# A change to a kernel

A Trainium2 kernel in raw Bass. Each change is traced through the code before it is run; then its result is given, and at the end why.

## The inputs

From the reference program:

~~~python
kernel_name = 'mk_gnn_resnorm_d1_gnn_r64_f66c49'
_drawn_inputs = setup_inputs
def setup_inputs(seed: int=0):
    np.random.seed(seed)
    _w = jnp.asarray
    def _rec_inputs():
        import jax
        import jax.numpy as jnp
        _gk = jax.random.key(seed)
        x = -0.000202 + 1 * jax.random.normal(jax.random.fold_in(_gk, 1), (100000, 128), jnp.float32)
        src = jax.random.randint(jax.random.fold_in(_gk, 2), (25000,), 0, 100000, jnp.int32)
        dst = jax.random.randint(jax.random.fold_in(_gk, 3), (25000,), 0, 100000, jnp.int32)
        _o = jnp.argsort(dst, stable=True)
        src = src[_o]
        dst = dst[_o]
        return (x, src, dst)
    x, src, dst = _rec_inputs()
    def _L0_gnn_setup():
        import jax, jax.numpy as jnp
        import numpy as np
        N_NODES = 50000
        N_EDGES = 12500
        H = 128
        T = 2
        key = jax.random.key(seed)
        ks = jax.random.split(key, 8)
        s = 0.05
        return {'h': jax.random.normal(ks[0], (N_NODES, H), jnp.float32), 'edges': jax.random.randint(ks[1], (N_EDGES, 2), 0, N_NODES, jnp.int64), 'W_msg': jax.random.normal(ks[2], (T, 2 * H, 2 * H), jnp.float32) * s, 'b_msg': jax.random.normal(ks[3], (T, 2 * H), jnp.float32) * s, 'W_ih': jax.random.normal(ks[4], (T, 3 * H, 2 * H), jnp.float32) * s, 'W_hh': jax.random.normal(ks[5], (T, 3 * H, H), jnp.float32) * s, 'b_ih': jax.random.normal(ks[6], (T, 3 * H), jnp.float32) * s, 'b_hh': jax.random.normal(ks[7], (T, 3 * H), jnp.float32) * s}
    _L0_gnn_all = _L0_gnn_setup()
    _L0_gnn_in = {k: v for k, v in _L0_gnn_all.items() if k in ('W_msg', 'b_msg', 'W_ih', 'W_hh', 'b_ih', 'b_hh')}
    del _L0_gnn_all
    return {'x': x, 'src': src, 'dst': dst, 'L0_gnn_W_msg': _L0_gnn_in['W_msg'], 'L0_gnn_b_msg': _L0_gnn_in['b_msg'], 'L0_gnn_W_ih': _L0_gnn_in['W_ih'], 'L0_gnn_W_hh': _L0_gnn_in['W_hh'], 'L0_gnn_b_ih': _L0_gnn_in['b_ih'], 'L0_gnn_b_hh': _L0_gnn_in['b_hh']}
def setup_inputs(seed=0):
    import zlib
    import numpy as np
    out = dict(_drawn_inputs(seed))
    spreads = {}
    factors = {'L0_gnn_b_msg': 6.613, 'L0_gnn_b_ih': 5.745, 'L0_gnn_b_hh': 8.0}
    for name, (base, spread) in spreads.items():
        noise = np.random.default_rng([zlib.crc32(name.encode()), seed]).standard_normal(out[name].shape)
        drawn = base * np.exp(spread * noise) if base else spread * noise
        out[name] = jnp.asarray(drawn.astype(out[name].dtype))
    for name, factor in factors.items():
        out[name] = (out[name] * factor).astype(out[name].dtype)
    return out
~~~

## The kernel

This version passes the check below. Parts that the changes do not touch are left out, as marked.

~~~python
from contextlib import ExitStack
import concourse.bass as bass
from concourse import mybir
P = 128
TILES = 4
SLOTS = P * TILES
RING = 4
SUB = 8
LN_RING = 8
QUAD = 4
UNIT = 3
UNITS_1 = 24
OUT_LAG = 8
FIRST = 2
SKIP = float(1 << 20)
EPS = 1e-5
ROUND = float(3 << 22)
F32 = mybir.dt.float32
F16 = mybir.dt.float16
BF16 = mybir.dt.bfloat16
I32 = mybir.dt.int32
ALU = mybir.AluOpType
ACT = mybir.ActivationFunctionType
def build(nc, x, src, dst, W_msg, b_msg, W_ih, W_hh, b_ih, b_hh, out):
    N, H = x.shape
    E = src.shape[0]
    assert H == P and W_msg.shape[0] == 2
    NB = -(-E // SLOTS)
    NT = NB * TILES
    EP = NB * SLOTS
    LAST = NB - 1
    FULL, REM = divmod(E, P)
    C1 = NT - P
    assert FULL == NT - 1 and 1 < REM < P - 1 and 0 < C1 < P and N < (1 << 17)
    SUBS = -(-N // (P * SUB))
    TAIL_P = (N - (SUBS - 1) * P * SUB) // SUB
    assert SUBS == 2 * NB and (SUBS - 1) * P * SUB + TAIL_P * SUB == N and 0 < TAIL_P < P
    QUADS = SUBS // QUAD
    assert SUBS - QUADS * QUAD == 2
    ROOT_STEPS = 12
    GUESS = float(0x5f3759df - (1 << 30) - (1 << 22))
    UNITS = -(-NT // UNIT)
    BATCH = 4
    BATCH_BLOCKS = BATCH * UNIT // TILES
    assert BATCH_BLOCKS * TILES == BATCH * UNIT
    UNIT_STEP = [10 + u * 37 // UNITS_1 for u in range(UNITS_1)] + [NB + u for u in range(UNITS - UNITS_1)]
    UNIT_OF = {g: u for u, g in enumerate(UNIT_STEP)}
    assert len(UNIT_OF) == UNITS and UNIT_STEP[UNITS_1 - 1] < NB - 1 and UNIT_STEP[-1] < 2 * NB - 6
    ctx = ExitStack()
    with ctx:
        def sb(name, shape, dt=F32):
            return ctx.enter_context(nc.sbuf_tensor(name, shape, dt))
        def ps(name):
            return ctx.enter_context(nc.psum_tensor(name, [P, SLOTS], F32))
        def sem(name):
            return ctx.enter_context(nc.semaphore(name))
        def sems(name, n):
            return [sem(f"{name}{k}") for k in range(n)]
        table = nc.dram_tensor("h_rows", [2 * EP, P], F32, kind="Internal").ap()
        xd_spill = nc.dram_tensor("xd_spill", [NB, P, SLOTS], F32, kind="Internal").ap()
        rows_d = nc.dram_tensor("rows_d", [3, EP], BF16, kind="Internal").ap()
        deg_d = nc.dram_tensor("deg_d", [1, EP], F32, kind="Internal").ap()
        srcf_d = nc.dram_tensor("srcf_d", [1, EP], F32, kind="Internal").ap()
        h1 = sb("h1", [P, EP])
        srcbuf = [sb(f"srcbuf{k}", [P, SLOTS]) for k in range(RING)]
        dstbuf = [sb(f"dstbuf{k}", [P, SLOTS]) for k in range(RING)]
        aT = [sb(f"aT{k}", [P, SLOTS]) for k in range(2)]
        dhT = [sb(f"dhT{k}", [P, SLOTS]) for k in range(2)]
        hT = [sb(f"hT{k}", [P, SLOTS]) for k in range(2)]
        rn = sb("rn", [P, SLOTS])
        zz = sb("zz", [P, SLOTS])
        dd = sb("dd", [P, SLOTS])
        same = [sb(f"same{k}", [P, SLOTS], BF16) for k in range(2)]
        degl = [sb(f"degl{k}", [6, SLOTS], BF16) for k in range(3)]
        deg_rep = [sb(f"deg_rep{k}", [P, SLOTS]) for k in range(2)]
        rows = sb("rows", [P, SLOTS])
        lnbuf = [sb(f"lnbuf{k}", [P, SUB, P]) for k in range(LN_RING)]
        WA = [sb(f"WA{t}", [P, 3 * P]) for t in range(2)]
        WD = [sb(f"WD{t}", [P, 3 * P]) for t in range(2)]
        WH = [sb(f"WH{t}", [P, 3 * P]) for t in range(2)]
        WB = [sb(f"WB{t}", [6, 3 * P], BF16) for t in range(2)]
        bias = [sb(f"bias{t}", [P, 4]) for t in range(2)]
# ... lines 83 to 102 left out
        psS, psD, psR, psZ, psN, psI, psH, psV = (ps(n) for n in ("psS", "psD", "psR", "psZ", "psN", "psI", "psH", "psV"))
        off = [12 * SLOTS]
        def over_h1(cols, dt=F32):
            a = h1[:, off[0]:off[0] + cols]
            off[0] += cols
            return a if dt is F32 else a.bitcast(dt)
# ... lines 109 to 152 left out
        deg_out = sem("deg_out")
# ... lines 154 to 170 left out
        degl_in = sems("degl_in", 3)
        deg_in = sems("deg_in", 2)
        xd_in = sems("xd_in", RING)
        srcbc_in = sems("srcbc_in", 2)
        src_turned = sem("src_turned")
        dst_turned = sem("dst_turned")
# ... lines 177 to 187 left out
        tanh_done = sem("tanh_done")
        diff_done = sem("diff_done")
        zd_done = sem("zd_done")
        updated = sem("updated")
        back_done = sem("back_done")
        rows_ready = sem("rows_ready")
        rows_out = sem("rows_out")
        ln_in = sems("ln_in", LN_RING)
        ln_out = sems("ln_out", LN_RING)
        ln_bn = sem("ln_bn")
        ln_chain = sem("ln_chain")
        ln_coef = sem("ln_coef")
        ln_done = sem("ln_done")
        above_ready = sem("above_ready")
        found = sem("found")
# ... lines 203 to 210 left out
        f_done = sem("f_done")
        final_out = sems("final_out", RING)
        block = ctx.enter_context(nc.Block())
        def cols(b):
            return slice(b * SLOTS, (b + 1) * SLOTS)
        def tcol(t):
            return slice(t * P, (t + 1) * P)
        def sub_rows(ap, s):
            a = s * P * SUB
            return ap[a:min(N, a + P * SUB), :].rearrange("(p r) f -> p r f", r=SUB)
        def sub_p(s):
            return TAIL_P if s == SUBS - 1 else P
        def unit_tiles(u):
            return range(u * UNIT, min(NT, (u + 1) * UNIT))
        def rank(c):
            return P if c == 0 else C1
        def table_rows(half, b):
            a = half * EP + b * SLOTS
            return table[a:a + SLOTS, :].rearrange("(p t) f -> p (t f)", t=TILES)
        @block.sync
        def _(sp):
            with nc.allow_non_contiguous_dma(reason="the first indices, one per partition"):
                for k, a in enumerate((src, dst)):
                    sp.dma_start(first_idx[:, k, :],
                                 a[0:FIRST * SLOTS].rearrange("(t p) -> p t", p=P)).then_inc(fast_in, 16)
            def whole_rows(k, a, start, t0, t1):
                c, p0, p1 = (0, t0, t1) if t1 <= P else (1, t0 - P, t1 - P)
                sp.dma_start(raw_idx[k][p0:p1, c * P:(c + 1) * P],
                             a[start:start + (t1 - t0) * P].rearrange("(t p) -> t p", p=P)).then_inc(lists_in, 16)
            def part_row(k, a, start, n, t, p0):
                c, t = divmod(t, P)
                sp.dma_start(raw_idx[k][t:t + 1, c * P + p0:c * P + p0 + n],
                             a[start:start + n].rearrange("(a n) -> a n", a=1)).then_inc(lists_in, 16)
            sp.wait_ge(pads_set, 1)
            for k, a, o in ((0, dst, 0), (1, dst, 1), (2, src, 0), (3, dst, -1)):
# ... lines 246 to 251 left out
                part_row(k, a, FULL * P + o, REM - o, FULL, 0)
            def row_load(g):
                b, k, d = g % NB, g % 2, g % 3
                if g >= 2:
                    sp.wait_ge(scan_a, g - 1)
                    if g - 2 < NB:
                        sp.wait_ge(scanned, g - 1)
                sp.dma_start(same[k][:, :], rows_d[0:1, cols(b)].broadcast_to([P, SLOTS])).then_inc(same_in[k], 16)
                if g >= 3:
                    sp.wait_ge(z_done, g - 2)
                for r in (1, 2):
                    sp.dma_start(degl[d][3 * (r - 1):3 * r, :],
                                 rows_d[r:r + 1, cols(b)].broadcast_to([3, SLOTS])).then_inc(degl_in[d], 16)
            def deg_load(b):
                k = b % 2
                if b >= 2:
                    sp.wait_ge(scanned, NB + b - 1)
                sp.dma_start(deg_rep[k][:, :], deg_d[:, cols(b)].broadcast_to([P, SLOTS])).then_inc(deg_in[k], 16)
            def src_load(u):
                k, t = u % 2, unit_tiles(u)
                n = len(t) * P
                if u >= 2:
                    sp.wait_ge(above_ready, u - 1)
                sp.dma_start(src_bc[k][:, 0:n], srcf_d[:, t[0] * P:t[0] * P + n].broadcast_to([P, n]))\
                  .then_inc(srcbc_in[k], 16)
            def ln_load(s):
                k = s % LN_RING
                if s >= LN_RING:
                    sp.wait_ge(ln_out[k], s // LN_RING * 16)
                sp.dma_start(lnbuf[k][0:sub_p(s)], sub_rows(x, s)).then_inc(ln_in[k], 16)
            def ln_store(s):
                k = s % LN_RING
                sp.wait_ge(ln_done, s + 1)
                sp.dma_start(sub_rows(out, s), lnbuf[k][0:sub_p(s)]).then_inc(ln_out[k], 16)
            def spill(b):
                k = b % RING
                sp.wait_ge(src_in[k], (b // RING + 1) * 16 * TILES)
                sp.dma_start(table_rows(1, b), srcbuf[k][:, :]).then_inc(src_spilled[k], 16)
                sp.wait_ge(dst_in[k], (b // RING + 1) * 16 * TILES)
                sp.dma_start(xd_spill[b], dstbuf[k][:, :]).then_inc(dst_spilled[k], 16)
            def rows_store(b):
                sp.wait_ge(rows_ready, b + 1)
                sp.dma_start(table_rows(0, b), rows[:, :]).then_inc(rows_out, 16)
            sp.wait_ge(deg_ready, 1)
            for k, t in enumerate((b_same, b_hi, b_lo)):
                sp.dma_start(rows_d[k, 0:P * P].rearrange("(t p) -> t p", p=P), t[:, 0:P]).then_inc(deg_out, 16)
                sp.dma_start(rows_d[k, P * P:EP].rearrange("(t p) -> t p", p=P),
                             t[0:C1, P:2 * P]).then_inc(deg_out, 16)
            sp.wait_ge(deg_out, 6 * 16)
            row_load(0)
            row_load(1)
            spill(0)
            for s in range(2):
                ln_load(s)
            for f, d, done in ((f_deg, deg_d, deg_out), (f_idx[2], srcf_d, srcf_out)):
                sp.dma_start(d[0, 0:P * P].rearrange("(t p) -> t p", p=P), f[:, 0:P]).then_inc(done, 16)
                sp.dma_start(d[0, P * P:EP].rearrange("(t p) -> t p", p=P), f[0:C1, P:2 * P]).then_inc(done, 16)
            sp.wait_ge(srcf_out, 2 * 16)
            src_load(0)
            src_load(1)
            for b in range(NB + 2):
                if 2 <= b:
                    rows_store(b - 2)
                if b + 2 < NB + 2:
                    row_load(b + 2)
                if b + 1 < NB:
                    spill(b + 1)
                if b < NB and b in UNIT_OF and UNIT_OF[b] + 2 < UNITS:
                    src_load(UNIT_OF[b] + 2)
                if 2 * b + 2 < SUBS:
                    ln_load(2 * b + 2)
                if b >= 2:
                    ln_store(2 * b - 4)
                if 2 * b + 3 < SUBS:
                    ln_load(2 * b + 3)
                if b >= 2:
                    ln_store(2 * b - 3)
                if b == NB - 1:
                    sp.wait_ge(deg_out, 8 * 16)
                    deg_load(0)
                    deg_load(1)
            def xd_load(b):
                k = b % RING
                if b < RING:
                    sp.wait_ge(dst_spilled[k], (LAST - k) // RING * 16 + 16)
                    sp.wait_ge(dst_turned, NB)
                else:
                    sp.wait_ge(y_done, b - RING + 1)
                sp.dma_start(dstbuf[k][:, :], xd_spill[b]).then_inc(xd_in[k], 16)
            xd_load(0)
            xd_load(1)
            for b in range(NB):
                if b + 2 < NB:
                    row_load(NB + b + 2)
                    deg_load(b + 2)
                    xd_load(b + 2)
                u = UNIT_OF.get(NB + b)
                if u is not None and u + 2 < UNITS:
                    src_load(u + 2)
        @block.gpsimd
        def _(pool):
            nc.gpsimd.memset(idw[:, :], 0.0).then_inc(consts, 1)
            pool.wait_ge(consts, 1)
            nc.gpsimd.affine_select(out=ident, in_=ident, compare_op=ALU.not_equal, fill=1.0,
                                    base=0, pattern=[[-1, P]], channel_multiplier=1).then_inc(consts, 1)
            nc.gpsimd.iota(own_i.rearrange("p (b t) -> p b t", t=TILES), pattern=[[SLOTS, NB], [1, TILES]], base=EP,
                           channel_multiplier=TILES).then_inc(own_set, 1)
            def gather(buf, rows_of, index, done):
                for t in range(TILES):
                    nc.gpsimd.indirect_dma_start(
                        out=buf[:, tcol(t)], out_offset=None, in_=rows_of,
                        in_offset=bass.IndirectOffsetOnAxis(ap=index(t), axis=0)).then_inc(done, 16)
            pool.wait_ge(fast_in, 2 * 16)
            for b in range(NB):
                k = b % RING
                if b == FIRST:
                    pool.wait_ge(idx_ready, 1)
                if b >= RING:
                    pool.wait_ge(src_turned, b - RING + 1)
                    pool.wait_ge(src_spilled[k], b // RING * 16)
                I, o = (first_idx, b * TILES) if b < FIRST else (idx, b * TILES)
                gather(srcbuf[k], x, lambda t: I[:, 0, o + t:o + t + 1], src_in[k])
                if b >= RING:
                    pool.wait_ge(dst_turned, b - RING + 1)
                    pool.wait_ge(dst_spilled[k], b // RING * 16)
                gather(dstbuf[k], x, lambda t: I[:, 1, o + t:o + t + 1], dst_in[k])
            def gather_2(b):
                g = NB + b
                k = g % RING
                pool.wait_ge(pos_ready, b // BATCH_BLOCKS + 1)
                pool.wait_ge(src_turned, g - RING + 1)
                if b < RING:
                    pool.wait_ge(src_spilled[k], g // RING * 16)
                gather(srcbuf[k], table, lambda t: pos[:, b * TILES + t:b * TILES + t + 1], src_in[k])
            def scatter(b):
                pool.wait_ge(f_done, b + 1)
                for t in range(TILES):
                    c = b * TILES + t
                    nc.gpsimd.indirect_dma_start(
                        out=out, out_offset=bass.IndirectOffsetOnAxis(ap=idx[:, 2, c:c + 1], axis=0),
                        in_=h1[:, tcol(c)], in_offset=None, bounds_check=N - 1, oob_is_err=False,
                    ).then_inc(final_out[b % RING], 16)
            for k in range(RING):
                pool.wait_ge(src_spilled[k], (LAST - k) // RING * 16 + 16)
            pool.wait_ge(rows_out, NB * 16)
            for b in range(NB):
                gather_2(b)
                if b == OUT_LAG:
                    for k in range(LN_RING):
                        pool.wait_ge(ln_out[k], (SUBS - 1 - k) // LN_RING * 16 + 16)
                if b >= OUT_LAG:
                    scatter(b - OUT_LAG)
            for b in range(NB - OUT_LAG, NB):
                scatter(b)
            for k in range(RING):
                pool.wait_ge(final_out[k], ((LAST - k) // RING + 1) * 16 * TILES)
        @block.tensor
        def _(pe):
            pe.wait_ge(consts, 2)
            def turn_ih(t, c, to):
                for o, g in enumerate((2, 0, 1)):
                    last = nc.tensor.transpose(to[:, o * P:(o + 1) * P], wih_sb[t][:, g, c * P:(c + 1) * P], ident)
                last.then_inc(w_turned, 1)
            def turn_hh(t, to):
                for g in range(3):
                    last = nc.tensor.transpose(to[:, g * P:(g + 1) * P], whh_sb[t][:, g, :], ident)
                last.then_inc(w_turned, 1)
# ... lines 419 to 501 left out
                nc.tensor.matmul(psZ[:, :], WH[t][:, P:2 * P], h, start=False, stop=False)
                nc.tensor.matmul(psZ[:, :], WA[t][:, z_], aT[v][:, :], start=False, stop=False)
                nc.tensor.matmul(psZ[:, :], WD[t][:, z_], dhT[v][:, :], start=False, stop=True).then_inc(z_done, 1)
            def back(g):
                t, b = divmod(g, NB)
                pe.wait_ge(updated, g + 1)
                if t == 0 and b >= 1:
                    pe.wait_ge(rows_ready, b)
                elif t == 1:
                    pe.wait_ge(rows_ready, NB)
                    if b >= 1:
                        pe.wait_ge(y_done, b)
                for k in range(TILES):
                    a = h1[:, tcol(b * TILES + k)] if t == 0 else hT[g % 2][:, tcol(k)]
                    last = nc.tensor.transpose(psH[:, tcol(k)], a, ident)
                last.then_inc(back_done, 1)
            def find_rows(u):
                pe.wait_ge(above_ready, u + 1)
                if u >= 1:
                    pe.wait_ge(signs_done, u)
                    pe.wait_ge(base_done, u)
                else:
                    pe.wait_ge(tables_ready, 1)
                for i in range(len(unit_tiles(u))):
                    n = 0
                    for c in range(2):
# ... lines 528 to 533 left out
            def spare(b):
                if b == 0:
                    pe.wait_ge(w_in[1], 6 * 16)
                    turn_ih(1, 0, psV)
                elif b == 1:
                    pe.wait_ge(w_copied, 4)
                    turn_ih(1, 1, psV)
                elif b == 2:
                    pe.wait_ge(w_copied, 5)
                    turn_hh(1, psV)
                elif b == 3:
                    pe.wait_ge(w_copied, 6)
                    mult_msg(1, 0, psV)
                elif b == 4:
                    pe.wait_ge(w_taken, 4)
                    mult_msg(1, 1, psV)
                elif b == 5:
                    pe.wait_ge(w_taken, 5)
                    mult_bias(1, psV)
                elif b == 6:
                    pe.wait_ge(w_taken, 6)
                    pe.wait_ge(own_set, 2)
                    for c in range(2):
                        last = nc.tensor.matmul(psV[0:rank(c), c:c + 1], own[0:1, c * P:c * P + rank(c)],
                                                ones_f[0:1, 0:1], start=True, stop=True)
                    last.then_inc(base_turned, 1)
                elif b in (7, 8):
                    pe.wait_ge(planes_ready, b - 6)
                    W = 2 * P + 1
                    if b == 7:
                        nc.tensor.matmul(psV[:, 0:W], idw[:, 0:P], planes[:, 0, :], start=True, stop=False)
                        last = nc.tensor.matmul(psV[:, 0:W], neg_id[0:C1, :], planes[0:C1, 1, :], start=False,
                                                stop=True)
                    else:
                        nc.tensor.matmul(psV[0:C1, 0:W], idw[0:C1, 0:C1], planes[0:C1, 1, :], start=True, stop=False)
                        last = nc.tensor.matmul(psV[0:C1, 0:W], idw[:, P:P + C1], planes[:, 0, :], start=False,
                                                stop=True)
                    last.then_inc(shifted, 1)
# ... lines 572 to 595 left out
        def _(act):
# ... lines 597 to 604 left out
            def copy_ih(t, c, from_, n):
                act.wait_ge(w_turned, n)
                nc.scalar.activation(wihT[t][:, c, :], from_[:, 0:3 * P], ACT.Copy).then_inc(w_copied, 1)
            def copy_hh(t, from_, n):
                act.wait_ge(w_turned, n)
                nc.scalar.activation(WH[t][:, :], from_[:, 0:3 * P], ACT.Copy).then_inc(w_copied, 1)
            copy_ih(0, 0, psS, 1)
            copy_ih(0, 1, psD, 2)
            def evac_h(b):
                act.wait_ge(dst_turned, b + 1)
                if b >= 2:
                    act.wait_ge(z_done, b - 1)
                    act.wait_ge(diff_done, b - 1)
                nc.scalar.activation(hT[b % 2][:, :], psD[:, :], ACT.Copy).then_inc(hT_ready, 1)
            def sigmoid_r(g):
                act.wait_ge(r_done, g + 1)
                if g >= 1:
                    act.wait_ge(updated, g)
                nc.scalar.activation(rn[:, :], psR[:, :], ACT.Sigmoid, bias=bias[g // NB][:, 0:1])\
                  .then_inc(r_ready, 1)
            def sigmoid_z(g):
                act.wait_ge(z_done, g + 1)
                if g >= 1:
                    act.wait_ge(zd_done, g)
                nc.scalar.activation(zz[:, :], psZ[:, :], ACT.Sigmoid, bias=bias[g // NB][:, 1:2])\
                  .then_inc(z_ready, 1)
            def tanh(g):
                act.wait_ge(npre_done, g + 1)
                nc.scalar.activation(rn[:, :], rn[:, :], ACT.Tanh, bias=bias[g // NB][:, 2:3]).then_inc(tanh_done, 1)
            def evac_rows(b):
                act.wait_ge(back_done, b + 1)
                if b >= 1:
                    act.wait_ge(rows_out, b * 16)
                nc.scalar.activation(rows[:, :], psH[:, :], ACT.Copy).then_inc(rows_ready, 1)
            def ln_apply(s, r0, r1):
                if not 0 <= s < SUBS:
                    return
                q, n, v = s // QUAD, sub_p(s), s // QUAD % 2
                if r0 == 0:
                    act.wait_ge(ln_coef, q + 1 if q < QUADS else q + 1 + s % QUAD)
                for r in range(r0, r1):
                    c = s % QUAD * SUB + r
                    last = nc.scalar.activation(lnbuf[s % LN_RING][0:n, r, :], lnbuf[s % LN_RING][0:n, r, :],
                                                ACT.Identity, bias=small[v][0:n, 4, c:c + 1],
                                                scale=small[v][0:n, 3, c:c + 1])
                if r1 == SUB:
                    last.then_inc(ln_done, 1)
            def mark_above(u):
                n = len(unit_tiles(u)) * P
                act.wait_ge(srcbc_in[u % 2], (u // 2 + 1) * 16)
                if u >= 1:
                    act.wait_ge(found, u)
                else:
                    act.wait_ge(tables_ready, 1)
                for c in range(2):
                    last = nc.scalar.activation(above[c][0:rank(c), 0:n], src_bc[u % 2][0:rank(c), 0:n], ACT.Sign,
                                                bias=edge_col[0:rank(c), c:c + 1])
                last.then_inc(above_ready, 1)
            def sum_signs(u):
                act.wait_ge(found, u + 1)
                for i, t in enumerate(unit_tiles(u)):
                    V = psV[:, i * (P + 1):i * (P + 1) + P]
# ... lines 667 to 669 left out
            def search(g):
                if g - 1 in UNIT_OF:
                    sum_signs(UNIT_OF[g - 1])
                if g in UNIT_OF:
                    mark_above(UNIT_OF[g])
            def spare(b):
                if b in (1, 2):
                    copy_ih(1, b - 1, psV, b + 3)
                elif b == 3:
                    copy_hh(1, psV, 6)
            evac_h(0)
            copy_hh(0, psR, 3)
            for b in range(NB):
                if b + 1 < NB:
                    evac_h(b + 1)
                spare(b)
                ln_apply(2 * b - 4, 0, 4)
                sigmoid_r(b)
                search(b)
                ln_apply(2 * b - 4, 4, 8)
                ln_apply(2 * b - 3, 0, 2)
                tanh(b)
                ln_apply(2 * b - 3, 2, 6)
                sigmoid_z(b)
                if b >= 1:
                    evac_rows(b - 1)
                ln_apply(2 * b - 3, 6, 8)
            evac_rows(LAST)
            for s in range(2 * NB - 4, SUBS):
                ln_apply(s, 0, SUB)
            def f_apply(b):
                act.wait_ge(f_coef, b // 2 + 1)
                S = f_small[b // 2 % 2]
                for t in range(TILES):
                    c, o = tcol(b * TILES + t), b % 2 * TILES + t
                    last = nc.scalar.activation(h1[:, c], h1[:, c], ACT.Identity, bias=S[:, 4, o:o + 1],
                                                scale=S[:, 3, o:o + 1])
                last.then_inc(f_done, 1)
            for b in range(NB):
                g = NB + b
                search(g)
                sigmoid_r(g)
                if b >= 4:
                    f_apply(b - 4)
                tanh(g)
                sigmoid_z(g)
            for b in range(NB - 4, NB):
                f_apply(b)
        @block.vector
        def _(dve):
            links = [0]
            def link(ins):
                links[0] += 1
                ins.then_inc(prep_v, 1)
                dve.wait_ge(prep_v, links[0])
# ... lines 725 to 756 left out
            for k, a in enumerate((psZ, psN, psI)):
                last = nc.vector.tensor_copy(idx[:, k, :], a[:, 0:NT])
            nc.vector.tensor_scalar(srcq[:, :], psZ[:, 0:NT], 0.25, None, ALU.mult).then_inc(idx_ready, 1)
            dve.wait_ge(w_in[0], 6 * 16)
            dve.wait_ge(w_in[1], 6 * 16)
# ... lines 762 to 781 left out
            def gate_bias(t):
                nc.vector.tensor_tensor(bias[t][:, 0:2], bi_col[t][:, 0:2], bh_col[t][:, 0:2], ALU.add)
                nc.vector.tensor_copy(bias[t][:, 2:3], bi_col[t][:, 2:3])
                return nc.vector.tensor_copy(bias[t][:, 3:4], bh_col[t][:, 2:3])
            def take(to, from_, n):
                dve.wait_ge(w_mult, n)
                return nc.vector.tensor_copy(to, from_).then_inc(w_taken, 1)
            def bias_rows(t, n):
                take(bias_f[0:6, :], psI[0:6, 0:3 * P] if t == 0 else psV[0:6, 0:3 * P], n)
# ... lines 791 to 818 left out
            def scan_dst(b):
                v = b % 2
                dve.wait_ge(hT_ready, b + 1)
                if b >= 1:
                    dve.wait_ge(scanned, b)
                nc.vector.tensor_tensor_scan(dhT[v][:, :], same[v][:, :], psD[:, :],
                                             dhT[1 - v][:, SLOTS - 1:SLOTS] if b >= 1 else 0.0,
                                             ALU.mult, ALU.add).then_inc(scanned, 1)
# ... lines 827 to 832 left out
            def reset_h(g):
                dve.wait_ge(r_ready, g + 1)
                dve.wait_ge(n_done, g + 1)
                nc.vector.scalar_tensor_tensor(out=rn[:, :], in0=psN[:, :], scalar=bias[g // NB][:, 3:4],
                                               in1=rn[:, :], op0=ALU.add, op1=ALU.mult).then_inc(rh_done, 1)
            def add_input(g):
                dve.wait_ge(i_done, g + 1)
                dve.wait_ge(rh_done, g + 1)
                nc.vector.tensor_tensor(rn[:, :], rn[:, :], psI[:, :], ALU.add).then_inc(npre_done, 1)
            def h_minus_n(g):
                t, b = divmod(g, NB)
                dve.wait_ge(tanh_done, g + 1)
                if t == 0:
                    dve.wait_ge(hT_ready, b + 1)
                nc.vector.tensor_tensor(dd[:, :], hT[g % 2][:, :] if t == 0 else h1[:, cols(b)], rn[:, :],
                                        ALU.subtract).then_inc(diff_done, 1)
            def update(g):
                t, b = divmod(g, NB)
                dve.wait_ge(z_ready, g + 1)
                dve.wait_ge(diff_done, g + 1)
                nc.vector.tensor_tensor(dd[:, :], zz[:, :], dd[:, :], ALU.mult).then_inc(zd_done, 1)
                dve.wait_ge(zd_done, g + 1)
                if t == 1:
                    dve.wait_ge(back_done, g - 1)
                nc.vector.tensor_tensor(h1[:, cols(b)] if t == 0 else hT[g % 2][:, :], rn[:, :], dd[:, :],
                                        ALU.add).then_inc(updated, 1)
            def root_step(S, T, c, scale, eps):
                if c == 0:
                    return nc.vector.tensor_scalar(S[:, 1, :], T[:, :, 2], scale * -0.5, eps * -0.5,
                                                   ALU.mult, ALU.add)
                if c == 1:
                    return nc.vector.tensor_scalar(S[:, 0, :].bitcast(I32), S[:, 1, :].bitcast(I32), -0.5, GUESS,
                                                   ALU.mult, ALU.add)
                if c % 3 == 2:
                    return nc.vector.tensor_tensor(S[:, 2, :], S[:, 0, :], S[:, 0, :], ALU.mult)
                if c % 3 == 0:
                    return nc.vector.tensor_tensor(S[:, 2, :], S[:, 2, :], S[:, 1, :], ALU.mult)
                return nc.vector.scalar_tensor_tensor(out=S[:, 0, :], in0=S[:, 2, :], scalar=1.5, in1=S[:, 0, :],
                                                      op0=ALU.add, op1=ALU.mult)
            def root_end(S, T, times):
                nc.vector.tensor_scalar(S[:, 3, :], S[:, 0, :], times, None, ALU.mult)
                return nc.vector.scalar_tensor_tensor(out=S[:, 4, :], in0=T[:, :, 1], scalar=-times, in1=S[:, 0, :],
                                                      op0=ALU.mult, op1=ALU.mult)
            def rows_of(T):
                return T.rearrange("p a (b c) -> p (a b) c", b=2)
            def ln_stats(s, pairs):
                k, n, v = s % LN_RING, sub_p(s), s // QUAD % 2
                if pairs[0] == 0:
                    dve.wait_ge(ln_in[k], (s // LN_RING + 1) * 16)
                for j in pairs:
                    last = nc.vector.bn_stats(st[v][0:n, s % QUAD * (SUB // 2) + j, :],
                                              lnbuf[k][0:n, 2 * j:2 * j + 2, :].rearrange("p r f -> p f r"))
                if pairs[-1] == SUB // 2 - 1:
                    last.then_inc(ln_bn, 1)
            chains = [0]
            def ln_root(q, s0, s1):
                v = q % 2
                n = sub_p(s1 - 1)
                c0, c1 = (s0 - q * QUAD) * SUB, (s1 - q * QUAD) * SUB
                S, T = small[v][0:n, :, c0:c1], rows_of(st[v][0:n, :, :])[:, c0:c1, :]
                dve.wait_ge(ln_bn, s1)
                if q >= 2:
                    dve.wait_ge(ln_done, (q - 1) * QUAD)
                for c in range(ROOT_STEPS - 1):
                    if c:
                        dve.wait_ge(ln_chain, chains[0])
                    root_step(S, T, c, 4.0 / P, EPS).then_inc(ln_chain, 1)
                    chains[0] += 1
                dve.wait_ge(ln_chain, chains[0])
                root_end(S, T, 2.0).then_inc(ln_coef, 1)
            def take_base(u):
                t = unit_tiles(u)
                n = len(t)
                dve.wait_ge(signs_done, u + 1)
                nc.vector.tensor_copy(base[:, t[0]:t[0] + n].rearrange("p (a b) -> p a b", b=1),
# ... lines 908 to 910 left out
            def place(i):
                t0, t1 = i * BATCH * UNIT, min(NT, (i + 1) * BATCH * UNIT)
                n, u1 = t1 - t0, min(UNITS, (i + 1) * BATCH)
                T, F, M, D = (f[:, 0:n] for f in find)
                s, o = signs[:, t0:t1], slice(t0, t1)
                def next_(ins):
                    finds[0] += 1
                    ins.then_inc(find_v, 1)
                    dve.wait_ge(find_v, finds[0])
# ... lines 920 to 928 left out
            def search(g):
                if g - 1 in UNIT_OF:
                    u = UNIT_OF[g - 1]
                    take_base(u)
                    if u % BATCH == BATCH - 1 or u == UNITS - 1:
                        place(u // BATCH)
            def spare(b):
                if b == 4:
                    take(WA[1][:, :], psV[:, 0:3 * P], 4)
                elif b == 5:
                    take(WD[1][:, :], psV[:, 0:3 * P], 5)
                elif b == 6:
                    bias_rows(1, 6).then_inc(w_ready, 1)
                    dve.wait_ge(own_set, 1)
                    nc.vector.tensor_copy(own[:, :], own_i).then_inc(own_set, 1)
                    dve.wait_ge(own_set, 2)
                    nc.vector.tensor_scalar(own_less[:, :], own[:, :], 254.0, None, ALU.subtract)
                    nc.vector.tensor_scalar(pad_up, f_idx[0], 0.0, 2.0 * (N + 1), ALU.is_lt, ALU.mult)
                    link(nc.vector.tensor_scalar(neg_id[0:C1, :], idw[0:C1, C1:C1 + P], -1.0, None, ALU.mult))
                    link(nc.vector.scalar_tensor_tensor(out=code, in0=f_idx[0], scalar=2.0, in1=pad_up, op0=ALU.mult,
                                                        op1=ALU.add))
                    link(nc.vector.tensor_tensor(code, code, f_same, ALU.subtract))
                elif b == 7:
                    link(nc.vector.tensor_scalar(pad_up, code, 1.0 / 512, -255.5 / 512, ALU.mult, ALU.add))
                    dve.wait_ge(base_turned, 1)
                    for c in range(2):
                        n = rank(c)
                        nc.vector.tensor_scalar(planes[0:n, c, P:P + 1], psV[0:n, c:c + 1], float(EP), None,
                                                ALU.subtract)
                        nc.vector.tensor_scalar(edge_col[0:n, c:c + 1], f_idx[0][0:n, c * P:c * P + 1], -1.0, 0.5,
                                                ALU.mult, ALU.add)
                        last = nc.vector.tensor_scalar(planes[0:n, c, 0:P], pad_up[0:n, tcol(c)], ROUND, ROUND,
                                                       ALU.add, ALU.subtract)
                    link(last)
                    nc.vector.memset(edge_col[0:1, 0:1], 1.0)
                    for c in range(2):
                        n = rank(c)
                        last = nc.vector.scalar_tensor_tensor(out=planes[0:n, c, P + 1:2 * P + 1],
                                                              in0=planes[0:n, c, 0:P], scalar=-512.0,
                                                              in1=code[0:n, tcol(c)], op0=ALU.mult, op1=ALU.add)
                    last.then_inc(planes_ready, 1)
                elif b in (8, 9):
                    c = b - 8
                    n = rank(c)
                    D = steps[0:n, c, :]
                    dve.wait_ge(shifted, c + 1)
                    link(nc.vector.tensor_tensor(D, planes[0:n, c, :], psV[0:n, 0:2 * P + 1], ALU.subtract))
                    if c == 0:
                        nc.vector.sem_inc(planes_ready, 1)
                    nc.vector.tensor_scalar(hi_tab[c][0:n, 0:P], D[:, 0:P], 32.0, None, ALU.mult)
                    nc.vector.tensor_scalar(lo_tab[c][0:n, 0:P], D[:, P + 1:2 * P + 1], 1.0 / 16, None, ALU.mult)
                    link(nc.vector.tensor_scalar(hi_tab[c][0:n, P:P + 1], D[:, P:P + 1], 0.5, None, ALU.mult))
                    last = nc.vector.scalar_tensor_tensor(out=lo_tab[c][0:n, P:P + 1], in0=D[:, P:P + 1], scalar=0.5,
                                                          in1=hi_tab[c][0:n, P:P + 1], op0=ALU.mult, op1=ALU.subtract)
                    if c == 1:
                        last.then_inc(tables_ready, 1)
            scan_src(0)
            scan_dst(0)
            for b in range(NB):
                if b >= 1:
                    update(b - 1)
                if b + 1 < NB:
                    scan_src(b + 1)
                    scan_dst(b + 1)
                spare(b)
                search(b)
                ln_stats(2 * b, range(0, 2))
                reset_h(b)
                ln_stats(2 * b, range(2, 4))
                ln_stats(2 * b + 1, range(0, 1))
                add_input(b)
                ln_stats(2 * b + 1, range(1, 3))
                h_minus_n(b)
                ln_stats(2 * b + 1, range(3, 4))
                if b % 2 == 1:
                    ln_root(b // 2, 2 * b - 2, 2 * b + 2)
            update(LAST)
            for s in range(QUADS * QUAD, SUBS):
                ln_root(QUADS, s, s + 1)
            def final_row(b):
                dve.wait_ge(xd_in[b % RING], (b // RING + 1) * 16)
                dve.wait_ge(back_done, NB + b + 1)
                dve.wait_ge(z_done, NB + b + 1)
                nc.vector.tensor_tensor(h1[:, cols(b)], psH[:, :], dstbuf[b % RING][:, :], ALU.add).then_inc(y_done, 1)
            def y_stats(b):
                v = b // 2 % 2
                dve.wait_ge(y_done, b + 1)
                for j in range(2):
                    a = h1[:, b * SLOTS + 2 * j * P:b * SLOTS + 2 * (j + 1) * P].rearrange("p (r f) -> p f r", r=2)
                    nc.vector.bn_stats(f_st[v][:, b % 2 * 2 + j, :], a).then_inc(f_bn, 1)
            def y_root(m, cs, blocks=2):
                v, n = m % 2, blocks * TILES
                S, T = f_small[v][:, :, 0:n], rows_of(f_st[v][:, :, :])[:, 0:n, :]
                for c in cs:
                    if c == 0:
                        dve.wait_ge(f_bn, 4 * m + 2 * blocks)
                        if m >= 2:
                            dve.wait_ge(f_done, 2 * m - 2)
                    else:
                        dve.wait_ge(f_chain, m * (ROOT_STEPS - 1) + c)
                    if c < ROOT_STEPS - 1:
                        root_step(S, T, c, 1.0 / P, EPS).then_inc(f_chain, 1)
                    else:
                        root_end(S, T, 1.0).then_inc(f_coef, 1)
            scan_src(NB)
            times_deg(0)
            for b in range(NB):
# ... lines 1036 to 1040 left out
                    scan_src(g + 1)
                    times_deg(b + 1)
                search(g)
                if b >= 2:
                    final_row(b - 2)
                    y_stats(b - 2)
                reset_h(g)
                if b >= 3 and b % 2 == 1:
                    y_root(m, range(0, 6))
                add_input(g)
                if b >= 3 and b % 2 == 1:
                    y_root(m, range(6, 12))
                h_minus_n(g)
            update(2 * NB - 1)
            for b in range(NB - 2, NB):
                final_row(b)
                y_stats(b)
            y_root((NB - 3) // 2, range(ROOT_STEPS))
            y_root((NB - 1) // 2, range(ROOT_STEPS), 1)
_INS = ["x", "src", "dst", "L0_gnn_W_msg", "L0_gnn_b_msg", "L0_gnn_W_ih", "L0_gnn_W_hh", "L0_gnn_b_ih", "L0_gnn_b_hh"]
def kernel(**inputs):
# ... lines 1062 to 1067 left out
    for name in _INS:
        a = np.ascontiguousarray(inputs[name])
        arrays[f"in_{name}"] = a
        args.append(nc.dram_tensor(f"in_{name}", a.shape, mb.dt.from_np(a.dtype), kind="ExternalInput").ap())
    out = nc.dram_tensor("out_rows", arrays["in_x"].shape, mb.dt.float32, kind="ExternalOutput").ap()
    build(nc, *args, out)
    r = run(nc, [arrays], core_ids=[0])
    return r.results[0]["out_rows"]
~~~

## The check

Each version is built for the chip and then run in the instruction-level simulator with its race detector on. The run must end, and the outputs must be finite and agree with the reference within bounds. A version can fail by a data race, a semaphore race, a deadlock, NaN or inf, wrong values, a read of memory that it has not written, or a refusal by the build. The simulator fills memory that was never written with NaN and refuses most reads of bytes that still belong to an earlier tile.

## Change 1, to the kernel above

~~~diff
--- before.py
+++ after.py
@@ -11,6 +11,7 @@
 UNIT = 3
 UNITS_1 = 24
 OUT_LAG = 8
+MORE = 5
 FIRST = 2
 SKIP = float(1 << 20)
 EPS = 1e-5
@@ -39,6 +40,12 @@
     assert SUBS - QUADS * QUAD == 2
     ROOT_STEPS = 12
     GUESS = float(0x5f3759df - (1 << 30) - (1 << 22))
+    STAT_STEP = [s * (NB + MORE) // SUBS for s in range(SUBS)]
+    APPLY_STEP = [STAT_STEP[min(SUBS - 1, s // QUAD * QUAD + QUAD - 1)] + 1 + s % QUAD // 2 for s in range(SUBS)]
+    STEPS = APPLY_STEP[-1] + 1
+    assert NB < STEPS <= NB + OUT_LAG
+    STATS = [[(s, j) for s in range(SUBS) if STAT_STEP[s] == g for j in range(SUB // 2)] for g in range(2 * NB)]
+    APPLIES = [[(s, r) for s in range(SUBS) if APPLY_STEP[s] == g for r in range(SUB)] for g in range(2 * NB)]
     UNITS = -(-NT // UNIT)
     BATCH = 4
     BATCH_BLOCKS = BATCH * UNIT // TILES
@@ -73,7 +80,7 @@
         same = [sb(f"same{k}", [P, SLOTS], BF16) for k in range(2)]
         degl = [sb(f"degl{k}", [6, SLOTS], BF16) for k in range(3)]
         deg_rep = [sb(f"deg_rep{k}", [P, SLOTS]) for k in range(2)]
-        rows = sb("rows", [P, SLOTS])
+        rows = [sb(f"rows{k}", [P, SLOTS]) for k in range(2)]
         lnbuf = [sb(f"lnbuf{k}", [P, SUB, P]) for k in range(LN_RING)]
         WA = [sb(f"WA{t}", [P, 3 * P]) for t in range(2)]
         WD = [sb(f"WD{t}", [P, 3 * P]) for t in range(2)]
@@ -191,7 +198,7 @@
         updated = sem("updated")
         back_done = sem("back_done")
         rows_ready = sem("rows_ready")
-        rows_out = sem("rows_out")
+        rows_out = sems("rows_out", 2)
         ln_in = sems("ln_in", LN_RING)
         ln_out = sems("ln_out", LN_RING)
         ln_bn = sem("ln_bn")
@@ -291,7 +298,15 @@
                 sp.dma_start(xd_spill[b], dstbuf[k][:, :]).then_inc(dst_spilled[k], 16)
             def rows_store(b):
                 sp.wait_ge(rows_ready, b + 1)
-                sp.dma_start(table_rows(0, b), rows[:, :]).then_inc(rows_out, 16)
+                sp.dma_start(table_rows(0, b), rows[b % 2][:, :]).then_inc(rows_out[b % 2], 16)
+            def stream(g):
+                loads = [s for s in range(SUBS) if STAT_STEP[s] == g + 1]
+                stores = [s for s in range(SUBS) if APPLY_STEP[s] == g]
+                for n in range(2):
+                    for s in loads[n:n + 1]:
+                        ln_load(s)
+                    for s in stores[n:n + 1]:
+                        ln_store(s)
             sp.wait_ge(deg_ready, 1)
             for k, t in enumerate((b_same, b_hi, b_lo)):
                 sp.dma_start(rows_d[k, 0:P * P].rearrange("(t p) -> t p", p=P), t[:, 0:P]).then_inc(deg_out, 16)
@@ -301,35 +316,29 @@
             row_load(0)
             row_load(1)
             spill(0)
-            for s in range(2):
-                ln_load(s)
+            for s in range(SUBS):
+                if STAT_STEP[s] == 0:
+                    ln_load(s)
             for f, d, done in ((f_deg, deg_d, deg_out), (f_idx[2], srcf_d, srcf_out)):
                 sp.dma_start(d[0, 0:P * P].rearrange("(t p) -> t p", p=P), f[:, 0:P]).then_inc(done, 16)
                 sp.dma_start(d[0, P * P:EP].rearrange("(t p) -> t p", p=P), f[0:C1, P:2 * P]).then_inc(done, 16)
             sp.wait_ge(srcf_out, 2 * 16)
             src_load(0)
             src_load(1)
-            for b in range(NB + 2):
+            for b in range(NB):
                 if 2 <= b:
                     rows_store(b - 2)
-                if b + 2 < NB + 2:
-                    row_load(b + 2)
+                row_load(b + 2)
                 if b + 1 < NB:
                     spill(b + 1)
-                if b < NB and b in UNIT_OF and UNIT_OF[b] + 2 < UNITS:
+                if b in UNIT_OF and UNIT_OF[b] + 2 < UNITS:
                     src_load(UNIT_OF[b] + 2)
-                if 2 * b + 2 < SUBS:
-                    ln_load(2 * b + 2)
-                if b >= 2:
-                    ln_store(2 * b - 4)
-                if 2 * b + 3 < SUBS:
-                    ln_load(2 * b + 3)
-                if b >= 2:
-                    ln_store(2 * b - 3)
-                if b == NB - 1:
-                    sp.wait_ge(deg_out, 8 * 16)
-                    deg_load(0)
-                    deg_load(1)
+                stream(b)
+            rows_store(NB - 2)
+            rows_store(NB - 1)
+            sp.wait_ge(deg_out, 8 * 16)
+            deg_load(0)
+            deg_load(1)
             def xd_load(b):
                 k = b % RING
                 if b < RING:
@@ -348,6 +357,7 @@
                 u = UNIT_OF.get(NB + b)
                 if u is not None and u + 2 < UNITS:
                     src_load(u + 2)
+                stream(NB + b)
         @block.gpsimd
         def _(pool):
             nc.gpsimd.memset(idw[:, :], 0.0).then_inc(consts, 1)
@@ -393,7 +403,8 @@
                     ).then_inc(final_out[b % RING], 16)
             for k in range(RING):
                 pool.wait_ge(src_spilled[k], (LAST - k) // RING * 16 + 16)
-            pool.wait_ge(rows_out, NB * 16)
+            for k in range(2):
+                pool.wait_ge(rows_out[k], (LAST - k) // 2 * 16 + 16)
             for b in range(NB):
                 gather_2(b)
                 if b == OUT_LAG:
@@ -505,9 +516,10 @@
             def back(g):
                 t, b = divmod(g, NB)
                 pe.wait_ge(updated, g + 1)
-                if t == 0 and b >= 1:
-                    pe.wait_ge(rows_ready, b)
-                elif t == 1:
+                if t == 0:
+                    if b >= 1:
+                        pe.wait_ge(rows_ready, b)
+                else:
                     pe.wait_ge(rows_ready, NB)
                     if b >= 1:
                         pe.wait_ge(y_done, b)
@@ -633,22 +645,20 @@
                 nc.scalar.activation(rn[:, :], rn[:, :], ACT.Tanh, bias=bias[g // NB][:, 2:3]).then_inc(tanh_done, 1)
             def evac_rows(b):
                 act.wait_ge(back_done, b + 1)
-                if b >= 1:
-                    act.wait_ge(rows_out, b * 16)
-                nc.scalar.activation(rows[:, :], psH[:, :], ACT.Copy).then_inc(rows_ready, 1)
-            def ln_apply(s, r0, r1):
-                if not 0 <= s < SUBS:
-                    return
-                q, n, v = s // QUAD, sub_p(s), s // QUAD % 2
-                if r0 == 0:
-                    act.wait_ge(ln_coef, q + 1 if q < QUADS else q + 1 + s % QUAD)
-                for r in range(r0, r1):
+                if b >= 2:
+                    act.wait_ge(rows_out[b % 2], b // 2 * 16)
+                nc.scalar.activation(rows[b % 2][:, :], psH[:, :], ACT.Copy).then_inc(rows_ready, 1)
+            def ln_apply(g, i0, i1):
+                for s, r in APPLIES[g][i0:i1]:
+                    q, n, v = s // QUAD, sub_p(s), s // QUAD % 2
+                    if r == 0:
+                        act.wait_ge(ln_coef, q + 1 if q < QUADS else q + 1 + s % QUAD)
                     c = s % QUAD * SUB + r
                     last = nc.scalar.activation(lnbuf[s % LN_RING][0:n, r, :], lnbuf[s % LN_RING][0:n, r, :],
                                                 ACT.Identity, bias=small[v][0:n, 4, c:c + 1],
                                                 scale=small[v][0:n, 3, c:c + 1])
-                if r1 == SUB:
-                    last.then_inc(ln_done, 1)
+                    if r == SUB - 1:
+                        last.then_inc(ln_done, 1)
             def mark_above(u):
                 n = len(unit_tiles(u)) * P
                 act.wait_ge(srcbc_in[u % 2], (u // 2 + 1) * 16)
@@ -683,20 +693,17 @@
                 if b + 1 < NB:
                     evac_h(b + 1)
                 spare(b)
-                ln_apply(2 * b - 4, 0, 4)
+                ln_apply(b, 0, 4)
                 sigmoid_r(b)
                 search(b)
-                ln_apply(2 * b - 4, 4, 8)
-                ln_apply(2 * b - 3, 0, 2)
+                ln_apply(b, 4, 10)
                 tanh(b)
-                ln_apply(2 * b - 3, 2, 6)
+                ln_apply(b, 10, 14)
                 sigmoid_z(b)
                 if b >= 1:
                     evac_rows(b - 1)
-                ln_apply(2 * b - 3, 6, 8)
+                ln_apply(b, 14, 2 * SUB)
             evac_rows(LAST)
-            for s in range(2 * NB - 4, SUBS):
-                ln_apply(s, 0, SUB)
             def f_apply(b):
                 act.wait_ge(f_coef, b // 2 + 1)
                 S = f_small[b // 2 % 2]
@@ -708,10 +715,13 @@
             for b in range(NB):
                 g = NB + b
                 search(g)
+                ln_apply(g, 0, 4)
                 sigmoid_r(g)
                 if b >= 4:
                     f_apply(b - 4)
+                ln_apply(g, 4, 10)
                 tanh(g)
+                ln_apply(g, 10, 2 * SUB)
                 sigmoid_z(g)
             for b in range(NB - 4, NB):
                 f_apply(b)
@@ -875,15 +885,22 @@
                                                       op0=ALU.mult, op1=ALU.mult)
             def rows_of(T):
                 return T.rearrange("p a (b c) -> p (a b) c", b=2)
-            def ln_stats(s, pairs):
-                k, n, v = s % LN_RING, sub_p(s), s // QUAD % 2
-                if pairs[0] == 0:
-                    dve.wait_ge(ln_in[k], (s // LN_RING + 1) * 16)
-                for j in pairs:
+            def ln_stats(g, i0, i1):
+                for s, j in STATS[g][i0:i1]:
+                    k, n, v = s % LN_RING, sub_p(s), s // QUAD % 2
+                    if j == 0:
+                        dve.wait_ge(ln_in[k], (s // LN_RING + 1) * 16)
                     last = nc.vector.bn_stats(st[v][0:n, s % QUAD * (SUB // 2) + j, :],
                                               lnbuf[k][0:n, 2 * j:2 * j + 2, :].rearrange("p r f -> p f r"))
-                if pairs[-1] == SUB // 2 - 1:
-                    last.then_inc(ln_bn, 1)
+                    if j == SUB // 2 - 1:
+                        last.then_inc(ln_bn, 1)
+            def ln_roots(g):
+                for q in range(QUADS):
+                    if STAT_STEP[q * QUAD + QUAD - 1] == g:
+                        ln_root(q, q * QUAD, q * QUAD + QUAD)
+                if STAT_STEP[SUBS - 1] == g:
+                    for s in range(QUADS * QUAD, SUBS):
+                        ln_root(QUADS, s, s + 1)
             chains = [0]
             def ln_root(q, s0, s1):
                 v = q % 2
@@ -992,19 +1009,15 @@
                     scan_dst(b + 1)
                 spare(b)
                 search(b)
-                ln_stats(2 * b, range(0, 2))
+                ln_stats(b, 0, 2)
                 reset_h(b)
-                ln_stats(2 * b, range(2, 4))
-                ln_stats(2 * b + 1, range(0, 1))
+                ln_stats(b, 2, 5)
                 add_input(b)
-                ln_stats(2 * b + 1, range(1, 3))
+                ln_stats(b, 5, 7)
                 h_minus_n(b)
-                ln_stats(2 * b + 1, range(3, 4))
-                if b % 2 == 1:
-                    ln_root(b // 2, 2 * b - 2, 2 * b + 2)
+                ln_stats(b, 7, SUB)
+                ln_roots(b)
             update(LAST)
-            for s in range(QUADS * QUAD, SUBS):
-                ln_root(QUADS, s, s + 1)
             def final_row(b):
                 dve.wait_ge(xd_in[b % RING], (b // RING + 1) * 16)
                 dve.wait_ge(back_done, NB + b + 1)
@@ -1044,13 +1057,18 @@
                 if b >= 2:
                     final_row(b - 2)
                     y_stats(b - 2)
+                ln_stats(g, 0, 2)
                 reset_h(g)
+                ln_stats(g, 2, 5)
                 if b >= 3 and b % 2 == 1:
                     y_root(m, range(0, 6))
                 add_input(g)
                 if b >= 3 and b % 2 == 1:
                     y_root(m, range(6, 12))
+                ln_stats(g, 5, 7)
                 h_minus_n(g)
+                ln_stats(g, 7, SUB)
+                ln_roots(g)
             update(2 * NB - 1)
             for b in range(NB - 2, NB):
                 final_row(b)
~~~

### Trace

1. The diff, hunk by hunk.
 - Constants: `MORE = 5`, then `STAT_STEP`, `APPLY_STEP`, `STEPS`, `STATS`, `APPLIES`, which schedule the layer-norm stream.
 - `rows` becomes two SBUF tiles of [128, 512] fp32; `rows_out` becomes two semaphores.
 - SP: `rows_store` picks by parity; a new `stream(g)` issues `ln_load`/`ln_store`; the first loads come from `STAT_STEP`; the loop shortens to NB with two trailing `rows_store` calls and moved `deg_load`s; `stream(NB + b)` enters the second loop.
 - Pool: the wait on `rows_out` becomes two waits.
 - PE: `back` has its branches regrouped.
 - ACT: `evac_rows` uses two buffers; `ln_apply(g, i0, i1)` slices `APPLIES[g]`; the tail loop over `range(2 * NB - 4, SUBS)` goes; calls enter the second pass.
 - DVE: `ln_stats(g, i0, i1)` slices `STATS[g]`; new `ln_roots(g)`; the tail roots move; calls enter the second pass.

2. Constants. E = 25000 gives NB = 49, NT = 196, LAST = 48. N = 100000 gives SUBS = 98, TAIL_P = 84, QUADS = 24, with subs 96 and 97 left over.

3. `STAT_STEP[s] = s * 54 // 98`. Steps run 0,0,1,1,2,2,3,3,4,4,5,6,6,7,7,8,8 for s = 0..16; s = 95 gives 5130 // 98 = 52, s = 96 gives 5184 // 98 = 52, s = 97 gives 5238 // 98 = 53. No step holds more than two subs, so `STATS[g]` has at most 8 entries, and the slices 0-2, 2-5, 5-7, 7-8 cover them all.

4. `APPLY_STEP`. Quad 0 ends at STAT 1: subs 0,1 at step 2 and 2,3 at step 3. Quad 2 ends at 6: 8,9 at step 7 and 10,11 at 8. Consecutive quad ends lie at least 2 steps apart (4 * 54 / 98 = 2.2), so full quads never share a step. Quad 23 ends at STAT_STEP[95] = 52: subs 92,93 at 53 and 94,95 at 54. For 96 and 97, `min(SUBS - 1, 99)` = 97, so the value is 53 + 1 + 0 = 54 for both. Step 54 therefore holds four subs: 94, 95, 96, 97. STEPS = 55, and the assertion 49 < 55 <= 57 holds without noticing.

5. Do the consumers of `APPLIES[54]` take all 32 entries? In the second ACT loop the slices are `ln_apply(g, 0, 4)`, `ln_apply(g, 4, 10)`, `ln_apply(g, 10, 2 * SUB)`, ending at index 16. The list is ordered by s, so 0..15 are subs 94 and 95, and 16..31 (subs 96 and 97) are never issued. The old tail loop that covered them is removed. `ln_done` ends at 96.

6. Does SP store them by another route? `stream(54)` builds stores = [94, 95, 96, 97], but `for n in range(2)` takes `stores[0:1]` and `stores[1:2]`, that is 94 and 95. No other `ln_store` call remains. Subs 96 and 97 are loaded (`stream(51)` and `stream(52)`, at most two loads each) and counted by DVE, but not stored.

7. Who waits for those stores? Pool at `b == OUT_LAG` executes `pool.wait_ge(ln_out[k], (SUBS - 1 - k) // LN_RING * 16 + 16)`. For k = 0 the value is 97 // 8 * 16 + 16 = 208, or 13 stores in slot 0: subs 0, 8, ..., 96. With 96 missing, `ln_out[0]` ends at 12 * 16 = 192. For k = 1 the target is also 208, and sub 97 is missing. The Pool stream stops there after `gather_2(8)`. `gather_2(9)` and every scatter come behind it, so `src_in` for later blocks never arrives and PE starves in its turn. This cannot resolve.

8. Does anything fail sooner? SP order first: `ln_load(s)` waits for `ln_store(s - 8)`. At step 7 the loads are [15, 16] and the stores [8, 9]; `stream` issues load 15, store 8, load 16, store 9, and load 16 needs `ln_out[0]` >= 32, which store 8 supplies. In general sub 4q+8 lands on the step of its predecessor store only as second load, since 4q+7 then shares that step. Likewise 4q+10 follows 4q+9. No SP cycle.

9. Does load 16 block ACT? Store 8 needs `ln_done` >= 9, reached at entry 7 of step 7, inside slice 4-10 and before `tanh(7)`. Store 9 needs entry 15, after `evac_rows(6)`, which waits `rows_out[0]` >= 48: stores 0, 2, 4, the last issued at SP step 6. It closes.

10. The `rows` ring. `evac_rows(b)` for b >= 2 waits for b // 2 stores of its parity, exactly those of earlier blocks, and each parity has its own semaphore, so a later store cannot fill an earlier count. For b = 48, 24 stores (0..46) are needed, and `rows_store(46)` is in SP step 48. The Pool targets are 25 * 16 for parity 0 and 24 * 16 for parity 1, matching 25 and 24 stores.

11. `small` and `st` reuse. `ln_root(q)` waits `ln_done` >= (q - 1) * 4, so quad q - 2 has been applied before its `small` half is rewritten. For q = 24 the count is 92, which is reached. Step 6 counts sub 12 (quad 3, other `st` half) before quad 2's root; `ln_bn` >= 12 is still a sound count in DVE order. In-place ACT writes on `lnbuf` come behind `ln_coef`, hence behind the statistics.

12. PE `back` keeps its conditions: for t = 0, b = 0 no wait, else `rows_ready` >= b; for t = 1 the same waits as before. `deg_load(0)` still follows `deg_out` >= 128. `rows` grows by 2 KiB per partition; lines 83 to 102 are left out, so no space total can be formed.

13. Weighing. Races in the ring and coefficient buffers close on their waits. The truncated step 54 is arithmetic on fixed constants, independent of schedule: two stores never issue, and Pool waits for 208 on `ln_out[0]` that stops at 192. The wait also precedes any output check, so the missing rows would not be reported as values first. The forecast is a hang.

Verdict before the run: it deadlocks (chance of passing: 3 in 100).

### Result

The version deadlocked.

~~~text
DeadlockException: Deadlock detected!
simulate(): machine quiescent with 5 timeline(s) still parked — deadlock:
  Core 0: PL is stuck at I-3125 (EventSemaphore, just after kernel.py:371): ln_out0 (Sem186) is 192 and must be >= 208. Everything found on this core that adds to it has run; SP I-1129 (DMACopy, kernel.py:292) is the last in program order.
  Core 0: ACT is stuck at I-10862 (EventSemaphore, just before kernel.py:635): r_done (Sem162) is 57 and must be >= 58. PE I-7058 (Matmult, kernel.py:501) would add 1, but comes 9 instructions after I-7045, where PE is stuck; 40 more instructions would add to it.
  Core 0: DVE is stuck at I-14533 (EventSemaphore, just before kernel.py:826): src_turned (Sem157) is 58 and must be >= 59. PE I-7049 (Matmult, kernel.py:473) would add 1, but comes 4 instructions after I-7045, where PE is stuck; 39 more instructions would add to it.
  Core 0: PE is stuck at I-7045 (EventSemaphore, just before kernel.py:473): src_in2 (Sem130) is 896 and must be >= 960. PL I-3145 (DMACopy, kernel.py:371) would add 16, but comes 14 instructions after I-3125, where PL is stuck; 39 more instructions would add to it.
  Core 0: SP is stuck at I-1211 (DMACopy, kernel.py:349): y_done (Sem204) is 6 and must be >= 7. DVE I-14556 (TensorTensor, kernel.py:1025) would add 1, but comes 14 instructions after I-14533, where DVE is stuck; 42 more instructions would add to it.
~~~

## Trying a fix

Steps 4 to 7 found this: `ln_out0` is 192 against 208 because `APPLY_STEP` gives subs 96 and 97 step 54 alongside 94 and 95. The repair must keep every step within two subs, so the leftover subs move one step later, which serves ACT's slices and `stream` together.

~~~diff
--- before.py
+++ after.py
@@ -42,5 +42,6 @@
     GUESS = float(0x5f3759df - (1 << 30) - (1 << 22))
     STAT_STEP = [s * (NB + MORE) // SUBS for s in range(SUBS)]
-    APPLY_STEP = [STAT_STEP[min(SUBS - 1, s // QUAD * QUAD + QUAD - 1)] + 1 + s % QUAD // 2 for s in range(SUBS)]
+    APPLY_STEP = [STAT_STEP[min(SUBS - 1, s // QUAD * QUAD + QUAD - 1)] + 1 + s % QUAD // 2 + s // (QUADS * QUAD)
+                  for s in range(SUBS)]
     STEPS = APPLY_STEP[-1] + 1
     assert NB < STEPS <= NB + OUT_LAG
~~~

Only subs 96 and 97 gain one, so step 55 holds 16 entries and two stores, and `STEPS` is 56, within 57. `ln_done` reaches 98 and `ln_out[0]` and `ln_out[1]` reach 208. The stores need ACT and DVE step 55, fed by gathers before Pool's wait in `b == OUT_LAG`, so no cycle appears. No space is added. The remaining risk is a fault in the scatters or later blocks, which the deadlock hid. Chance of passing: 90 in 100.

The patched version passed the check.

The pass confirms that the moved subs are applied and stored and that Pool gets past its wait; the patched version was not run on a chip. It cures the fault, and puts the last two subs one step later. "The repair must keep every step within two subs" is too strong: longer slices and a longer loop in `stream` would also serve. The assertion on `STEPS` still bounds no step's length; one on `APPLIES` would.

## Why change 1 failed

A computed schedule is complete only if each consumer covers the longest list. Here `for n in range(2)` and `ln_apply(g, 10, 2 * SUB)` fix the limit at two subs a step, while the clamp in `APPLY_STEP` breaks it at the ragged last quad.

In the passing kernel, ACT's calls inside its first loop apply subs 0 to 93, its loop over `range(2 * NB - 4, SUBS)` applies subs 94 to 97, and the stores up to `ln_store(2 * b - 3)` with b = 50 cover every sub.

A chip would hang too: the missing increments come from instructions that the program does not contain.

The trace in hindsight. The forecast of a hang was right, and steps 4 to 7 decided it.

Step 4 holds on a recount: `STAT_STEP[3]` = 1 and `STAT_STEP[7]` = 378 // 98 = 3, so these quad ends are two apart.

Step 8 holds for the loads that it names: `STAT_STEP[15]` = 810 // 98 = 8 and `STAT_STEP[16]` = 864 // 98 = 8, so `stream(7)` loads that pair. For q = 1, subs 11 and 12 are both at 6, so 4q+7 shares the step of 4q+8.

The patched version's pass bears out that the two leftover subs were all that Pool lacked.

To carry over. When a fixed per-step schedule is replaced by computed lists, evaluate the lists at every step, those of the ragged last group included, and compare the longest list with every slice and loop bound that consumes it, and with the final semaphore count awaited.
